# A change to a kernel

A Trainium2 kernel in Tile. Each change is traced through the code before it is run; then its result is given, and at the end why.

## The inputs

From the reference program:

~~~python
kernel_name = 'mk_adj_resnorm_d2_adj_512_7a4ee6'
def setup_inputs(seed: int = 0):
    np.random.seed(seed)
    _w = jnp.asarray
    def _rec_inputs():
        import jax
        import jax.numpy as jnp
        _gk = jax.random.key(seed)
        x = -0.0002928 + 1 * jax.random.normal(jax.random.fold_in(_gk, 1), (128, 128, 512), jnp.float32)
        _a = jax.random.bernoulli(jax.random.fold_in(_gk, 2), 0.125, (128, 128))
        _af = _a.astype(jnp.float32)
        adj = _af
        return x, adj
    x, adj = _rec_inputs()
    def _L0_gnn_setup():
        import jax, jax.numpy as jnp
        import numpy as np
        B, N, D, H = (4, 2048, 512, 8)
        HD = D // H
        key = jax.random.key(seed)
        ks = jax.random.split(key, 10)
        x = jax.random.normal(ks[0], (B, N, D), dtype=jnp.float32)
        adj = (jax.random.uniform(ks[1], (N, N)) < 0.1).astype(jnp.float32)
        s = 1.0 / np.sqrt(D)
        Wq = jax.random.normal(ks[2], (D, D), dtype=jnp.float32) * s
        Wk = jax.random.normal(ks[3], (D, D), dtype=jnp.float32) * s
        Wv = jax.random.normal(ks[4], (D, D), dtype=jnp.float32) * s
        Wo = jax.random.normal(ks[5], (D, D), dtype=jnp.float32) * s
        bq = jnp.zeros((D,), jnp.float32)
        bk = jnp.zeros((D,), jnp.float32)
        bv = jnp.zeros((D,), jnp.float32)
        bo = jnp.zeros((D,), jnp.float32)
        return {'x': x, 'adj': adj, 'Wq': Wq, 'bq': bq, 'Wk': Wk, 'bk': bk, 'Wv': Wv, 'bv': bv, 'Wo': Wo, 'bo': bo}
    _L0_gnn_all = _L0_gnn_setup()
    _L0_gnn_in = {k: v for k, v in _L0_gnn_all.items() if k in ('Wq', 'bq', 'Wk', 'bk', 'Wv', 'bv', 'Wo', 'bo', )}
    del _L0_gnn_all
    def _L1_gnn_setup():
        import jax, jax.numpy as jnp
        import numpy as np
        ALPHA = 0.2
        key = jax.random.key(seed)
        k0, k1, k2, k3 = jax.random.split(key, 4)
        B, N, C, F = (64, 1024, 512, 512)
        x = jax.random.normal(k0, (B, N, C), dtype=jnp.float32)
        W = jax.random.normal(k1, (C, F), dtype=jnp.float32) * (1.414 / np.sqrt(C + F))
        a = jax.random.normal(k2, (2 * F, 1), dtype=jnp.float32) * (1.414 / np.sqrt(2 * F + 1))
        beta = jnp.ones((1,), dtype=jnp.float32)
        mask = (jax.random.uniform(k3, (N, N)) < 0.3).astype(jnp.float32)
        return {'x': x, 'W': W, 'a': a, 'beta': beta, 'mask': mask}
    _L1_gnn_all = _L1_gnn_setup()
    _L1_gnn_in = {k: v for k, v in _L1_gnn_all.items() if k in ('W', 'a', 'beta', )}
    del _L1_gnn_all
    return {
        "x": x,
        "adj": adj,
        "L0_gnn_Wq": _L0_gnn_in["Wq"],
        "L0_gnn_bq": _L0_gnn_in["bq"],
        "L0_gnn_Wk": _L0_gnn_in["Wk"],
        "L0_gnn_bk": _L0_gnn_in["bk"],
        "L0_gnn_Wv": _L0_gnn_in["Wv"],
        "L0_gnn_bv": _L0_gnn_in["bv"],
        "L0_gnn_Wo": _L0_gnn_in["Wo"],
        "L0_gnn_bo": _L0_gnn_in["bo"],
        "L1_gnn_W": _L1_gnn_in["W"],
        "L1_gnn_a": _L1_gnn_in["a"],
        "L1_gnn_beta": _L1_gnn_in["beta"],
    }
~~~

## The kernel

This version passes the check below.

~~~python
from contextlib import ExitStack
import concourse.bass as bass
import concourse.tile as tile
from concourse import mybir
from concourse.masks import make_identity
from concourse._compat import with_exitstack
F32 = mybir.dt.float32
AF = mybir.ActivationFunctionType
ALU = mybir.AluOpType
AX = mybir.AxisListType
P = 128
Q = 32
EPS = 1e-5
ALPHA = 0.2
NEG = 1000000000.0
@with_exitstack
def gnn_two_layers(
    ctx: ExitStack,
    tc: tile.TileContext,
    x: bass.AP,
    adj: bass.AP,
    wq: bass.AP,
    bq: bass.AP,
    wk: bass.AP,
    bk: bass.AP,
    wv: bass.AP,
    bv: bass.AP,
    wo: bass.AP,
    bo: bass.AP,
    w1: bass.AP,
    a1: bass.AP,
    beta: bass.AP,
    out: bass.AP,
):
    nc = tc.nc
    B, N, D = x.shape
    H = 8
    HD = D // H
    NC = D // P
    HP = H // 2
    G = 2
    NG = B // G
    HF = D // 2
    SCALE = 1.0 / HD**0.5
    assert N == P and NC == 2 * G and HP == NC
    cpool = ctx.enter_context(tc.tile_pool(name="const", bufs=1))
    grp = ctx.enter_context(tc.tile_pool(name="grp", bufs=2))
    wk2 = ctx.enter_context(tc.tile_pool(name="wk2", bufs=2))
    st = ctx.enter_context(tc.tile_pool(name="st", bufs=3))
    ps_mm = ctx.enter_context(tc.tile_pool(name="ps_mm", bufs=4, space=bass.MemoryType.PSUM))
    ps_tr = ctx.enter_context(tc.tile_pool(name="ps_tr", bufs=2, space=bass.MemoryType.PSUM))
    ps_sc = ctx.enter_context(tc.tile_pool(name="ps_sc", bufs=1, space=bass.MemoryType.PSUM))
    def load_blocks(g):
        t = grp.tile([P, G, 4, P], F32, tag="xb", name=f"xblk_{g}", bufs=3)
        for a in range(4):
            nc.sync.dma_start(
                out=t[a * Q : (a + 1) * Q].rearrange("r t b d -> r (t b) d"),
                in_=x[g * G : (g + 1) * G, :, a * P : (a + 1) * P].rearrange(
                    "t (b r) d -> r (t b) d", r=Q
                ),
            )
        return t
    def load_x(b):
        t = wk2.tile([P, D], F32, tag="x", name=f"x_{b}", bufs=5)
        nc.sync.dma_start(out=t, in_=x[b])
        return t
    def turned(name):
        return cpool.tile([P, NC, D], F32, tag=name, name=name)
    def load_turned(t, src, cols):
        for a in range(4):
            nc.sync.dma_start(
                out=t[a * Q : (a + 1) * Q, :, cols],
                in_=src[a * P : (a + 1) * P, cols].rearrange("(m c) f -> c m f", c=Q),
            )
    def broadcast(pool, src, n, name):
        t = pool.tile([P, n], F32, tag=name, name=name)
        nc.scalar.dma_start(out=t, in_=src.rearrange("(o n) -> o n", o=1).broadcast_to([P, n]))
        return t
    def column(src, name):
        t = cpool.tile([P, NC], F32, tag=name, name=name)
        nc.scalar.dma_start(out=t, in_=src.rearrange("(c p) -> p c", p=P))
        return t
    wv_sb, wq_sb, wk_sb = turned("wv_sb"), turned("wq_sb"), turned("wk_sb")
    xblk = {0: load_blocks(0)}
    for half in range(2):
        cols = slice(half * HF, (half + 1) * HF)
        load_turned(wq_sb, wq, cols)
        load_turned(wk_sb, wk, cols)
        if half == 0:
            bq_c = column(bq, "bq_c")
            bk_c = column(bk, "bk_c")
    load_turned(wv_sb, wv, slice(0, D))
    adj_sb = cpool.tile([P, N], F32, tag="adj_sb", name="adj_sb")
    nc.scalar.dma_start(out=adj_sb, in_=adj)
    xblk[1] = load_blocks(1)
    xn = {0: load_x(0)}
    bo_b = broadcast(cpool, bo, D, "bo_b")
    bv_c = column(bv, "bv_c")
    beta_b = broadcast(cpool, beta, 1, "beta_b")
    a_b = broadcast(grp, a1.rearrange("f o -> (f o)"), 2 * D, "xb0")
    wo_sb = cpool.tile([P, NC, D], F32, tag="wo_sb", name="wo_sb")
    nc.sync.dma_start(out=wo_sb, in_=wo.rearrange("(c p) f -> p c f", p=P))
    w1_sb = cpool.tile([P, NC, D + 2], F32, tag="w1_sb", name="w1_sb")
    for half in range(2):
        nc.sync.dma_start(
            out=w1_sb[:, :, half * (HF + 2) : half * (HF + 2) + HF],
            in_=w1[:, half * HF : (half + 1) * HF].rearrange("(c p) f -> p c f", p=P),
        )
    ident = cpool.tile([P, P], F32, tag="ident", name="ident")
    make_identity(nc, ident)
    ones = cpool.tile([P, P], F32, tag="ones", name="ones")
    nc.gpsimd.memset(ones, 1.0)
    mhalf = cpool.tile([P, 1], F32, tag="mhalf", name="mhalf")
    nc.gpsimd.memset(mhalf, -0.5)
    amask = cpool.tile([P, N], F32, tag="amask", name="amask")
    nc.vector.tensor_scalar(amask, adj_sb, 1.0, NEG, ALU.subtract, ALU.mult)
    beta_i = cpool.tile([P, P], F32, tag="beta_i", name="beta_i")
    nc.vector.tensor_scalar(beta_i, ident, beta_b, None, ALU.mult)
    W1 = ((0, HF + 2), (HF + 2, HF))
    for c in range(NC):
        for j in range(2):
            col = st.tile([P, 2], F32, tag="wa", name=f"wa_{c}_{j}", bufs=2)
            for half in range(2):
                t = wk2.tile([P, HF], F32, tag="u", name=f"wa_t_{c}_{j}_{half}")
                nc.vector.tensor_tensor(
                    t, w1_sb[:, c, half * (HF + 2) : half * (HF + 2) + HF],
                    a_b[:, j * D + half * HF : j * D + (half + 1) * HF], ALU.mult,
                )
                nc.vector.reduce_sum(col[:, half : half + 1], t, axis=AX.X)
            nc.vector.tensor_tensor(
                w1_sb[:, c, HF + j : HF + j + 1], col[:, 0:1], col[:, 1:2], ALU.add
            )
    xT, qT, kT, vb = {}, {}, {}, {}
    def turn_x(g, t):
        if t == 0:
            xT[g] = grp.tile([P, NC, G * N], F32, tag="xT", name=f"xT_{g}")
        nc.vector.transpose(
            xT[g][:, :, t * N : (t + 1) * N].rearrange("p m (b r) -> p b m r", r=Q),
            xblk[g][:, t].rearrange("p b (m c) -> p b m c", c=Q),
        )
    def stage_a_v(b):
        g, i = divmod(b, G)
        pv = ps_mm.tile([P, D], F32, tag="mm", name=f"pv_{b}")
        for c in range(NC):
            nc.tensor.matmul(
                pv, xT[g][:, c, i * N : (i + 1) * N], wv_sb[:, c, :],
                start=(c == 0), stop=(c == NC - 1),
            )
        t = wk2.tile([P, D], F32, tag="v", name=f"v_{b}", bufs=3)
        nc.scalar.copy(t, pv)
        vb[b] = t
    def stage_a_qk(g, i, w_sb, b_c, tiles, name):
        if i == 0:
            tiles[g] = grp.tile([P, NC, G * N], F32, tag=name, name=f"{name}_{g}")
        pq = ps_mm.tile([P, 2, G * N], F32, tag="mm", name=f"p{name}_{g}_{i}")
        for k in range(2):
            m = 2 * i + k
            for c in range(NC):
                nc.tensor.matmul(
                    pq[:, k, :], w_sb[:, c, m * P : (m + 1) * P], xT[g][:, c, :],
                    start=(c == 0), stop=(c == NC - 1),
                )
        dst = tiles[g][:, 2 * i : 2 * i + 2, :]
        bias = b_c[:, 2 * i : 2 * i + 2]
        nc.vector.tensor_tensor(
            dst, pq, bias.rearrange("p (m o) -> p m o", o=1).broadcast_to([P, 2, G * N]), ALU.add
        )
    attn, xr = {}, {}
    def stage_b_scores(b):
        g, i = divmod(b, G)
        psc = ps_sc.tile([P, 2, HP, N], F32, tag="sc", name=f"psc_{b}")
        rows = slice(i * N, (i + 1) * N)
        for m in range(HP):
            for j in range(2):
                feats = slice(j * HD, (j + 1) * HD)
                nc.tensor.matmul(
                    psc[:, j, m, :], qT[g][feats, m, rows], kT[g][feats, m, rows],
                    start=True, stop=True,
                )
        return psc
    def stage_b_softmax(b, psc):
        s = wk2.tile([P, H, N], F32, tag="s", name=f"s_{b}")
        nc.vector.scalar_tensor_tensor(
            s, psc.rearrange("p j m n -> p (j m) n"), SCALE,
            amask.rearrange("p (o n) -> p o n", o=1).broadcast_to([P, H, N]),
            ALU.mult, ALU.add,
        )
        nmax = st.tile([P, H], F32, tag="nmax", name=f"nmax_{b}")
        nc.vector.tensor_reduce(nmax, s, AX.X, ALU.max, negate=True)
        rsum = st.tile([P, H], F32, tag="rsum", name=f"rsum_{b}")
        for h in range(H):
            nc.scalar.activation(
                s[:, h, :], s[:, h, :], AF.Exp, bias=nmax[:, h : h + 1],
                accum_out=rsum[:, h : h + 1],
            )
        rinv = st.tile([P, H], F32, tag="rinv", name=f"rinv_{b}")
        nc.vector.reciprocal(rinv, rsum)
        nc.gpsimd.tensor_tensor(
            s, s, rinv.rearrange("p (h o) -> p h o", o=1).broadcast_to([P, H, N]), ALU.mult
        )
        attn[b] = s
        r = wk2.tile([P, D], F32, tag="xr", name=f"xr_{b}", bufs=3)
        nc.gpsimd.tensor_tensor(r, xn.pop(b), bo_b, ALU.add)
        xr[b] = r
    attnT, oT, x1 = {}, {}, {}
    def stage_c_transpose(b, half):
        if half == 0:
            attnT[b] = wk2.tile([P, H, N], F32, tag="attnT", name=f"attnT_{b}")
        pt = ps_tr.tile([P, HP, N], F32, tag="tr", name=f"pat_{b}_{half}")
        for m in range(HP):
            nc.tensor.transpose(pt[:, m, :], attn[b][:, half * HP + m, :], ident)
        dst = attnT[b][:, half * HP : (half + 1) * HP, :]
        if half == 0:
            nc.scalar.copy(dst, pt)
        else:
            nc.vector.tensor_copy(dst, pt)
            del attn[b]
    def stage_c_av(b):
        po = ps_mm.tile([P, NC, N], F32, tag="mm", name=f"po_{b}")
        for m in range(HP):
            for j in range(2):
                h = 2 * m + j
                nc.tensor.matmul(
                    po[j * HD : (j + 1) * HD, m, :],
                    vb[b][:, h * HD : (h + 1) * HD],
                    attnT[b][:, j * HP + m, :],
                    start=True, stop=True,
                )
        t = wk2.tile([P, NC, N], F32, tag="oT", name=f"oT_{b}")
        nc.vector.tensor_tensor(
            t, po, bv_c.rearrange("p (m o) -> p m o", o=1).broadcast_to([P, NC, N]), ALU.add
        )
        oT[b] = t
        del attnT[b], vb[b]
    def rstd_of(src, name):
        stats = st.tile([P, nc.vector.BN_STATS_DIM], F32, tag="stats", name=f"stats_{name}")
        nc.vector.bn_stats(stats, src)
        mv = st.tile([P, nc.vector.BN_AGGR_DIM], F32, tag="mv", name=f"mv_{name}")
        nc.vector.bn_aggr(mv, stats)
        ve = st.tile([P, 1], F32, tag="ve", name=f"ve_{name}")
        nc.vector.tensor_scalar(ve, mv[:, 1:2], EPS, None, ALU.add)
        rstd = st.tile([P, 1], F32, tag="rstd", name=f"rstd_{name}")
        nc.gpsimd.tensor_tensor(rstd, ve, mhalf, ALU.pow)
        return mv, rstd
    def stage_c_out(b):
        pw = ps_mm.tile([P, D], F32, tag="mm", name=f"pw_{b}")
        for c in range(NC):
            nc.tensor.matmul(
                pw, oT[b][:, c, :], wo_sb[:, c, :], start=(c == 0), stop=(c == NC - 1)
            )
        y = wk2.tile([P, D], F32, tag="y", name=f"y_{b}")
        nc.vector.tensor_tensor(y, pw, xr[b], ALU.add)
        t = wk2.tile([P, D], F32, tag="x1", name=f"x1_{b}", bufs=5)
        mv, rstd = rstd_of(y, f"c{b}")
        nc.vector.tensor_scalar(t, y, mv[:, 0:1], rstd, ALU.subtract, ALU.mult)
        x1[b] = t
        del oT[b], xr[b]
    x1T, h1, att = {}, {}, {}
    def stage_d_transpose(b):
        pt = ps_tr.tile([P, NC, N], F32, tag="tr", name=f"px1_{b}")
        for c in range(NC):
            nc.tensor.transpose(pt[:, c, :], x1[b][:, c * P : (c + 1) * P], ident)
        t = wk2.tile([P, NC, N], F32, tag="x1T", name=f"x1T_{b}")
        nc.scalar.copy(t, pt)
        x1T[b] = t
    def stage_d_h(b, half):
        if half == 0:
            h1[b] = wk2.tile([P, 2 * (HF + 2)], F32, tag="h1", name=f"h1_{b}", bufs=3)
        t = h1[b]
        at, n = W1[half]
        ph = ps_mm.tile([P, D], F32, tag="mm", name=f"ph_{b}_{half}")
        for c in range(NC):
            nc.tensor.matmul(
                ph[:, :n], x1T[b][:, c, :], w1_sb[:, c, at : at + n],
                start=(c == 0), stop=(c == NC - 1),
            )
        nc.scalar.copy(t[:, at : at + n], ph[:, :n])
        if half == 0:
            d = wk2.tile([P, P], F32, tag="diag", name=f"diag_{b}")
            nc.vector.tensor_scalar(d, ident, t[:, HF + 1 : HF + 2], None, ALU.mult)
            att[b] = d
        else:
            del x1T[b]
    def stage_d_softmax(b):
        s1 = h1[b][:, HF : HF + 1]
        pb = ps_tr.tile([P, N], F32, tag="tr", name=f"pb_{b}")
        nc.tensor.matmul(pb, ones, att.pop(b), start=True, stop=True)
        v = wk2.tile([P, N], F32, tag="ev", name=f"ev_{b}")
        nc.vector.scalar_tensor_tensor(v, pb, s1, adj_sb, ALU.add, ALU.mult)
        e = wk2.tile([P, N], F32, tag="ee", name=f"ee_{b}")
        nc.vector.scalar_tensor_tensor(e, v, ALPHA, v, ALU.mult, ALU.max)
        nmax = st.tile([P, 1], F32, tag="emax", name=f"emax_{b}")
        nc.vector.tensor_reduce(nmax, e, AX.X, ALU.max, negate=True)
        rsum = st.tile([P, 1], F32, tag="esum", name=f"esum_{b}")
        nc.scalar.activation(e, e, AF.Exp, bias=nmax, accum_out=rsum)
        rinv = st.tile([P, 1], F32, tag="einv", name=f"einv_{b}")
        nc.vector.reciprocal(rinv, rsum)
        t = wk2.tile([P, N], F32, tag="att", name=f"att_{b}")
        nc.vector.scalar_tensor_tensor(t, e, rinv, beta_i, ALU.mult, ALU.add)
        att[b] = t
    def stage_f_transpose(b):
        pt = ps_tr.tile([P, N], F32, tag="tr", name=f"pat1_{b}")
        nc.tensor.transpose(pt, att.pop(b), ident)
        t = wk2.tile([P, N], F32, tag="attT1", name=f"attT1_{b}")
        nc.vector.tensor_copy(t, pt)
        att[b] = t
    def stage_f_out(b):
        py = ps_mm.tile([P, D], F32, tag="mm", name=f"py_{b}")
        t = h1.pop(b)
        hv = t.rearrange("p (o n) -> p o n", o=2)[:, :, :HF]
        nc.tensor.matmul(py, att.pop(b), hv, start=True, stop=True)
        ex = wk2.tile([P, D], F32, tag="ex", name=f"ex_{b}")
        nc.scalar.activation(ex, py, AF.Exp)
        u = wk2.tile([P, D], F32, tag="u", name=f"u_{b}")
        nc.vector.scalar_tensor_tensor(u, py, 0.0, x1.pop(b), ALU.max, ALU.add)
        nc.vector.scalar_tensor_tensor(u, ex, 1.0, u, ALU.min, ALU.add)
        mv, rstd = rstd_of(u, f"f{b}")
        nmr = st.tile([P, 1], F32, tag="nmr", name=f"nmr_{b}")
        nc.vector.scalar_tensor_tensor(nmr, mv[:, 0:1], -1.0, rstd, ALU.mult, ALU.mult)
        o = wk2.tile([P, D], F32, tag="o", name=f"o_{b}")
        nc.scalar.activation(o, u, AF.Identity, bias=nmr, scale=rstd)
        nc.sync.dma_start(out=out[b], in_=o)
    def step(b):
        g, i = divmod(b + 1, G)
        a, s = g < NG, 0 <= b < B
        c, d, f = 0 <= b - 1 < B, 0 <= b - 2 < B, 0 <= b - 3 < B
        if i == 0 and g + 2 < NG:
            xblk[g + 2] = load_blocks(g + 2)
        if b >= 0 and b + 1 < B:
            xn[b + 1] = load_x(b + 1)
        if a:
            stage_a_qk(g, i, wq_sb, bq_c, qT, "qT")
        if f:
            stage_f_out(b - 3)
        if d:
            stage_d_transpose(b - 2)
        if a:
            stage_a_qk(g, i, wk_sb, bk_c, kT, "kT")
        if g + 1 < NG:
            turn_x(g + 1, i)
        if c:
            stage_c_transpose(b - 1, 0)
        if d:
            stage_d_h(b - 2, 0)
        if c:
            stage_c_transpose(b - 1, 1)
        if d:
            stage_d_h(b - 2, 1)
        if c:
            stage_c_av(b - 1)
        if s:
            psc = stage_b_scores(b)
        if d:
            stage_d_softmax(b - 2)
        if s:
            stage_b_softmax(b, psc)
            stage_a_v(b)
        if c:
            stage_c_out(b - 1)
        if d:
            stage_f_transpose(b - 2)
    with tc.manual_schedule(engines={mybir.EngineType.PE}):
        for t in range(G):
            turn_x(0, t)
        for b in range(-1, B + 3):
            step(b)
_INS = [
    "x", "adj", "L0_gnn_Wq", "L0_gnn_bq", "L0_gnn_Wk", "L0_gnn_bk", "L0_gnn_Wv", "L0_gnn_bv",
    "L0_gnn_Wo", "L0_gnn_bo", "L1_gnn_W", "L1_gnn_a", "L1_gnn_beta",
]
_OUTS = [((128, 128, 512), "float32")]
def kernel(**inputs):
    import numpy as _np
    import concourse.bacc as _bacc
    import concourse.tile as _tile
    from concourse import mybir as _mybir
    from concourse.bass_utils import run_bass_kernel_spmd as _run
    nc = _bacc.Bacc("TRN2", target_bir_lowering=False, num_devices=1)
    arrays, args = {}, []
    for name in _INS:
        a = _np.ascontiguousarray(inputs[name])
        arrays[f"in_{name}_dram"] = a
        args.append(nc.dram_tensor(f"in_{name}_dram", a.shape, _mybir.dt.from_np(a.dtype), kind="ExternalInput").ap())
    for i, (shape, dtype) in enumerate(_OUTS):
        dt = _mybir.dt.from_np(_np.dtype(dtype))
        args.append(nc.dram_tensor(f"out_{i}_dram", shape, dt, kind="ExternalOutput").ap())
    with _tile.TileContext(nc) as tc:
        gnn_two_layers(tc, *args)
    r = _run(nc, [arrays], core_ids=[0])
    got = tuple(r.results[0][f"out_{i}_dram"] for i in range(len(_OUTS)))
    return got[0]
~~~

## The check

Each version is built for the chip and then run in the instruction-level simulator with its race detector on. The run must end, and the outputs must be finite and agree with the reference within bounds. A version can fail by a data race, a semaphore race, a deadlock, NaN or inf, wrong values, a read of memory that it has not written, or a refusal by the build. The simulator fills memory that was never written with NaN and refuses most reads of bytes that still belong to an earlier tile. Tile gives a tile its slot at its first write; tiles of one tag take their slots in the order in which the code first writes them, while other ready work may be reordered; a deadlock over slots is found when the kernel is built.

## Change 1, to the kernel above

~~~diff
--- before.py
+++ after.py
@@ -100,36 +100,39 @@
     a_b = broadcast(grp, a1.rearrange("f o -> (f o)"), 2 * D, "xb0")
     wo_sb = cpool.tile([P, NC, D], F32, tag="wo_sb", name="wo_sb")
     nc.sync.dma_start(out=wo_sb, in_=wo.rearrange("(c p) f -> p c f", p=P))
-    w1_sb = cpool.tile([P, NC, D + 2], F32, tag="w1_sb", name="w1_sb")
-    for half in range(2):
-        nc.sync.dma_start(
-            out=w1_sb[:, :, half * (HF + 2) : half * (HF + 2) + HF],
-            in_=w1[:, half * HF : (half + 1) * HF].rearrange("(c p) f -> p c f", p=P),
-        )
+    w1_sb = cpool.tile([P, NC, D], F32, tag="w1_sb", name="w1_sb")
+    nc.sync.dma_start(out=w1_sb, in_=w1.rearrange("(c p) f -> p c f", p=P))
     ident = cpool.tile([P, P], F32, tag="ident", name="ident")
     make_identity(nc, ident)
-    ones = cpool.tile([P, P], F32, tag="ones", name="ones")
-    nc.gpsimd.memset(ones, 1.0)
     mhalf = cpool.tile([P, 1], F32, tag="mhalf", name="mhalf")
     nc.gpsimd.memset(mhalf, -0.5)
     amask = cpool.tile([P, N], F32, tag="amask", name="amask")
     nc.vector.tensor_scalar(amask, adj_sb, 1.0, NEG, ALU.subtract, ALU.mult)
     beta_i = cpool.tile([P, P], F32, tag="beta_i", name="beta_i")
     nc.vector.tensor_scalar(beta_i, ident, beta_b, None, ALU.mult)
-    W1 = ((0, HF + 2), (HF + 2, HF))
-    for c in range(NC):
+    wa_row = [cpool.tile([P, D], F32, tag=f"wa_row{j}", name=f"wa_row{j}") for j in range(2)]
+    wa_col = cpool.tile([P, 2, NC], F32, tag="wa_col", name="wa_col")
+    def wa_columns():
         for j in range(2):
-            col = st.tile([P, 2], F32, tag="wa", name=f"wa_{c}_{j}", bufs=2)
-            for half in range(2):
-                t = wk2.tile([P, HF], F32, tag="u", name=f"wa_t_{c}_{j}_{half}")
-                nc.vector.tensor_tensor(
-                    t, w1_sb[:, c, half * (HF + 2) : half * (HF + 2) + HF],
-                    a_b[:, j * D + half * HF : j * D + (half + 1) * HF], ALU.mult,
-                )
-                nc.vector.reduce_sum(col[:, half : half + 1], t, axis=AX.X)
-            nc.vector.tensor_tensor(
-                w1_sb[:, c, HF + j : HF + j + 1], col[:, 0:1], col[:, 1:2], ALU.add
-            )
+            for c in range(NC):
+                t = wk2.tile([P, D], F32, tag="u", name=f"wa_t_{j}_{c}")
+                nc.vector.scalar_tensor_tensor(
+                    t, w1_sb[:, c, :], 1.0, a_b[:, j * D : (j + 1) * D], ALU.mult, ALU.mult,
+                    accum_out=wa_col[:, j, c : c + 1],
+                )
+    def wa_rows():
+        for j in range(2):
+            pt = ps_tr.tile([P, NC, P], F32, tag="tr", name=f"pwa_{j}")
+            for c in range(NC):
+                nc.tensor.transpose(
+                    pt[:, c, :], wa_col[:, j, c : c + 1].broadcast_to([P, P]), ident
+                )
+            mean = st.tile([P, 1], F32, tag="wm", name=f"wa_mean_{j}")
+            row = wa_row[j]
+            nc.vector.tensor_copy(row, pt.rearrange("p c n -> p (c n)"))
+            nc.vector.reduce_sum(mean, row, axis=AX.X)
+            nc.vector.tensor_scalar(mean, mean, 1.0 / D, None, ALU.mult)
+            nc.vector.tensor_scalar(row, row, mean, None, ALU.subtract)
     xT, qT, kT, vb = {}, {}, {}, {}
     def turn_x(g, t):
         if t == 0:
@@ -199,7 +202,7 @@
             s, s, rinv.rearrange("p (h o) -> p h o", o=1).broadcast_to([P, H, N]), ALU.mult
         )
         attn[b] = s
-        r = wk2.tile([P, D], F32, tag="xr", name=f"xr_{b}", bufs=3)
+        r = wk2.tile([P, D], F32, tag="xr", name=f"xr_{b}", bufs=2)
         nc.gpsimd.tensor_tensor(r, xn.pop(b), bo_b, ALU.add)
         xr[b] = r
     attnT, oT, x1 = {}, {}, {}
@@ -250,41 +253,25 @@
             )
         y = wk2.tile([P, D], F32, tag="y", name=f"y_{b}")
         nc.vector.tensor_tensor(y, pw, xr[b], ALU.add)
-        t = wk2.tile([P, D], F32, tag="x1", name=f"x1_{b}", bufs=5)
         mv, rstd = rstd_of(y, f"c{b}")
+        s12 = st.tile([P, 2], F32, tag="s12", name=f"s12_{b}")
+        for j in (1, 0):
+            z = wk2.tile([P, D], F32, tag="u", name=f"ya_{b}_{j}")
+            nc.vector.scalar_tensor_tensor(
+                z, y, 1.0, wa_row[j], ALU.mult, ALU.mult, accum_out=s12[:, j : j + 1]
+            )
+        nc.vector.tensor_scalar(s12, s12, rstd, None, ALU.mult)
+        att[b] = s12
+        t = wk2.tile([P, D], F32, tag="x1", name=f"x1_{b}", bufs=4)
         nc.vector.tensor_scalar(t, y, mv[:, 0:1], rstd, ALU.subtract, ALU.mult)
         x1[b] = t
         del oT[b], xr[b]
-    x1T, h1, att = {}, {}, {}
-    def stage_d_transpose(b):
-        pt = ps_tr.tile([P, NC, N], F32, tag="tr", name=f"px1_{b}")
-        for c in range(NC):
-            nc.tensor.transpose(pt[:, c, :], x1[b][:, c * P : (c + 1) * P], ident)
-        t = wk2.tile([P, NC, N], F32, tag="x1T", name=f"x1T_{b}")
-        nc.scalar.copy(t, pt)
-        x1T[b] = t
-    def stage_d_h(b, half):
-        if half == 0:
-            h1[b] = wk2.tile([P, 2 * (HF + 2)], F32, tag="h1", name=f"h1_{b}", bufs=3)
-        t = h1[b]
-        at, n = W1[half]
-        ph = ps_mm.tile([P, D], F32, tag="mm", name=f"ph_{b}_{half}")
-        for c in range(NC):
-            nc.tensor.matmul(
-                ph[:, :n], x1T[b][:, c, :], w1_sb[:, c, at : at + n],
-                start=(c == 0), stop=(c == NC - 1),
-            )
-        nc.scalar.copy(t[:, at : at + n], ph[:, :n])
-        if half == 0:
-            d = wk2.tile([P, P], F32, tag="diag", name=f"diag_{b}")
-            nc.vector.tensor_scalar(d, ident, t[:, HF + 1 : HF + 2], None, ALU.mult)
-            att[b] = d
-        else:
-            del x1T[b]
+    att, zT = {}, {}
     def stage_d_softmax(b):
-        s1 = h1[b][:, HF : HF + 1]
+        s12 = att.pop(b)
+        s1 = s12[:, 0:1]
         pb = ps_tr.tile([P, N], F32, tag="tr", name=f"pb_{b}")
-        nc.tensor.matmul(pb, ones, att.pop(b), start=True, stop=True)
+        nc.tensor.transpose(pb, s12[:, 1:2].broadcast_to([P, P]), ident)
         v = wk2.tile([P, N], F32, tag="ev", name=f"ev_{b}")
         nc.vector.scalar_tensor_tensor(v, pb, s1, adj_sb, ALU.add, ALU.mult)
         e = wk2.tile([P, N], F32, tag="ee", name=f"ee_{b}")
@@ -304,11 +291,22 @@
         t = wk2.tile([P, N], F32, tag="attT1", name=f"attT1_{b}")
         nc.vector.tensor_copy(t, pt)
         att[b] = t
+    def stage_f_aggregate(b):
+        pz = ps_mm.tile([P, NC, N], F32, tag="mm", name=f"pz_{b}")
+        t = att.pop(b)
+        for c in range(NC):
+            nc.tensor.matmul(
+                pz[:, c, :], x1[b][:, c * P : (c + 1) * P], t, start=True, stop=True
+            )
+        zT[b] = wk2.tile([P, NC, N], F32, tag="zT", name=f"zT_{b}")
+        nc.scalar.copy(zT[b], pz)
     def stage_f_out(b):
         py = ps_mm.tile([P, D], F32, tag="mm", name=f"py_{b}")
-        t = h1.pop(b)
-        hv = t.rearrange("p (o n) -> p o n", o=2)[:, :, :HF]
-        nc.tensor.matmul(py, att.pop(b), hv, start=True, stop=True)
+        z = zT.pop(b)
+        for c in range(NC):
+            nc.tensor.matmul(
+                py, z[:, c, :], w1_sb[:, c, :], start=(c == 0), stop=(c == NC - 1)
+            )
         ex = wk2.tile([P, D], F32, tag="ex", name=f"ex_{b}")
         nc.scalar.activation(ex, py, AF.Exp)
         u = wk2.tile([P, D], F32, tag="u", name=f"u_{b}")
@@ -323,46 +321,46 @@
     def step(b):
         g, i = divmod(b + 1, G)
         a, s = g < NG, 0 <= b < B
-        c, d, f = 0 <= b - 1 < B, 0 <= b - 2 < B, 0 <= b - 3 < B
+        c, f = 0 <= b - 1 < B, 0 <= b - 2 < B
         if i == 0 and g + 2 < NG:
             xblk[g + 2] = load_blocks(g + 2)
         if b >= 0 and b + 1 < B:
             xn[b + 1] = load_x(b + 1)
+        if c:
+            stage_c_av(b - 1)
+        if s:
+            psc = stage_b_scores(b)
+        if f:
+            stage_f_aggregate(b - 2)
+        if s:
+            stage_b_softmax(b, psc)
+            stage_a_v(b)
+        if b == 1:
+            wa_rows()
+        if c:
+            stage_c_out(b - 1)
+        if f:
+            stage_f_out(b - 2)
         if a:
             stage_a_qk(g, i, wq_sb, bq_c, qT, "qT")
-        if f:
-            stage_f_out(b - 3)
-        if d:
-            stage_d_transpose(b - 2)
+        if c:
+            stage_d_softmax(b - 1)
+        if s:
+            stage_c_transpose(b, 0)
         if a:
             stage_a_qk(g, i, wk_sb, bk_c, kT, "kT")
         if g + 1 < NG:
             turn_x(g + 1, i)
+        if b == 0:
+            wa_columns()
+        if s:
+            stage_c_transpose(b, 1)
         if c:
-            stage_c_transpose(b - 1, 0)
-        if d:
-            stage_d_h(b - 2, 0)
-        if c:
-            stage_c_transpose(b - 1, 1)
-        if d:
-            stage_d_h(b - 2, 1)
-        if c:
-            stage_c_av(b - 1)
-        if s:
-            psc = stage_b_scores(b)
-        if d:
-            stage_d_softmax(b - 2)
-        if s:
-            stage_b_softmax(b, psc)
-            stage_a_v(b)
-        if c:
-            stage_c_out(b - 1)
-        if d:
-            stage_f_transpose(b - 2)
+            stage_f_transpose(b - 1)
     with tc.manual_schedule(engines={mybir.EngineType.PE}):
         for t in range(G):
             turn_x(0, t)
-        for b in range(-1, B + 3):
+        for b in range(-1, B + 2):
             step(b)
 _INS = [
     "x", "adj", "L0_gnn_Wq", "L0_gnn_bq", "L0_gnn_Wk", "L0_gnn_bk", "L0_gnn_Wv", "L0_gnn_bv",
~~~

### Trace

1. The diff, hunk by hunk.
 - Setup: `w1_sb` becomes [P, NC, D] with one DMA. `ones`, `W1` and tag `wa` go. `wa_row0/1`, `wa_col`, `wa_columns()` (tag `u`) and `wa_rows()` (PSUM tag `tr`, `st` tag `wm`) arrive.
 - `xr` goes from 3 buffers to 2.
 - `stage_c_out`: adds `s12`, two `u` tiles with `accum_out`, and a store into `att[b]`; `x1` goes from 5 buffers to 4.
 - `stage_d_transpose` and `stage_d_h` go, with tags `x1T`, `h1` and `diag`. `stage_d_softmax` transposes a broadcast column.
 - `stage_f_aggregate` is new (PSUM `mm`, SBUF `zT`); `stage_f_out` runs four accumulating matmuls.
 - `step`: the whole order is changed and the loop ends at `B + 2`; `g, i = divmod(b + 1, G)` stays.

2. Does the folded algebra hold? `wa_col[p, j, c]` is the sum over f of w1[c*128+p, f]*a_j[f]. `x1` is (y - mean)*rstd, so x1·wa equals rstd * sum of y*(wa - mean(wa)). `wa_rows` subtracts exactly that mean (sum times 1/D), and `s12` is multiplied by `rstd`. The algebra agrees.

3. Does the aggregate have the right orientation? The stationary operand is `x1[b][:, c*P:(c+1)*P]` [j, d], and the moving one is `t` = attT [j, i]. The output is [d, i], the transpose of att·x1. Then `z[:, c, :]` as stationary against `w1_sb[:, c, :]` gives [i, f], summed over four c. `beta_i` is inside att, so the beta term is carried too. Each `pz` chunk is 128 columns with start and stop at once; four chunks fill 2 KiB, one bank, and none accumulates across another's start. Closed.

4. Are the broadcast transposes legal? `wa_col[:, j, c:c+1].broadcast_to([P, P])` is an SBUF fp32 operand with free step 0 and 128 partitions. The output row n, column p holds wa[p], which is the wanted row replica. For `pb`, column j of every row holds s2[j], as the old `ones` times diagonal product gave. The Trainium skill (TensorE page) gives out = in.T @ identity, consistent with this.

5. Who writes `wa_col` and `wa_row` before they are read? `wa_columns()` is traced at step 0 and reads `w1_sb` and `a_b`, both loaded in the preamble. `wa_rows()` is traced at step 1, before `stage_c_out(0)` in that step, the first reader of `wa_row`. Each of the eight accumulator columns is written. Closed.

6. Can slots cycle? PSUM: `mm` 4 banks, `tr` 2, `sc` 4096 bytes = 2 banks; total 8, unchanged. At step 1, `tr` takes `pwa_0`, `pwa_1` after `pat_0_0`, `pat_0_1`, whose evacuations depend only on earlier work. `xr`: `xr_1` is written at step 1 before `stage_c_out(0)` reads `xr_0`; two are live, and two slots exist. `x1`: `x1_b` lives from step b+1 to step b+2, so at most two are live in four slots. `u`: each tile's readers are traced before the second next first write. `zT`, `s12` and `attnT` have at most two live. No cycle appears.

7. Space shrinks: `x1T`, `h1`, `diag`, `ones`, one `x1` and one `xr` leave, while `wa_row` (4096 bytes), `zT` (4096) and small tiles enter. No sum is needed.

8. Do the dictionary names survive? `att[b-1]` is set in `stage_c_out(b-1)`, popped and reset in `stage_d_softmax(b-1)`, replaced by `stage_f_transpose(b-1)`, and popped by `stage_f_aggregate` at the next step. `att` is defined later in the function than `stage_c_out`, but before any call. At b = 129, `f` is 127, so the last output is stored. Closed.

9. Now the reordered `step` against its producers. `stage_a_v(b)` reads `xT[g]`; for b = 0, `xT[0]` is complete through the two `turn_x(0, t)` before the loop. `stage_c_transpose(b, 0)` follows `stage_b_softmax(b)` in the same step, and `stage_c_av(b - 1)` uses `attnT` and `vb` of the step before. Good.

10. Is `qT[g]` whole when `stage_b_scores(b)` reads it? Writers: `m = 2 * i + k`, `dst = tiles[g][:, 2 * i : 2 * i + 2, :]`. Thus a call with i = 0 writes blocks 0 and 1, and one with i = 1 writes blocks 2 and 3.
 - Step -1: divmod(0, 2) = (0, 0). Blocks 0, 1 of `qT_0` and `kT_0` are written.
 - Step 0: divmod(1, 2) = (0, 1). The new order is `stage_b_scores(0)`, softmax, `stage_a_v(0)`, and only then `stage_a_qk(0, 1, wq_sb, ...)` and the k call.
 - `stage_b_scores(0)` loops `for m in range(HP)` with HP = 4, reading `qT[0][feats, m, rows]` and `kT[0][feats, m, rows]` at m = 2 and 3.
 Nothing has written those blocks at that point in the code.

11. Could scheduling save it? PE is under `manual_schedule`, so the score matmuls precede the projections for i = 1 in PE order. Dependencies come from access history: a read traced before the write yields a write-after-read edge, making the later vector add wait for the scores. The old `step` put both `stage_a_qk` calls ahead of the scores, and that order is gone. The tile already has its slot from the blocks 0, 1 write, so no slot fault intervenes; the read reaches bytes never written.

12. Middle and last trips: at b = 2, step 1 writes blocks 0, 1 of group 1 and step 2 writes blocks 2, 3 after `stage_b_scores(2)`. From g = 2, the slot is reused, and those bytes belong to group g-2's tile. Odd b is sound: step 1 reads group 0, complete after step 0. Step 126 = (63, 1) repeats the fault. Every even batch is affected.

13. Weighing: space, slots, algebra and bank use close. The read in step 10 is certain on every schedule and occurs at the first scores, batch 0. NaN would follow from it only downstream. The forecast is a read of never-written `qT_0`/`kT_0` blocks 2 and 3.

Verdict before the run: it reads memory that it has not written, or goes out of bounds (chance of passing: 3 in 100).

### Result

The version read memory that it had not written, or went out of bounds.

~~~text
RuntimeError: Attempt to read data for sbuf tensor qT_0_153 (id: 30) accessed memory that's uninitialized
~~~

## Trying a fix

Step 10 found it: the uninitialized read of `qT_0_153` is `stage_b_scores(0)` taking blocks 2 and 3. Both projection calls, q and k, must finish one step before an even batch. Shifting their index by one keeps the new order, but needs each `xT` whole earlier too.

~~~diff
--- before.py
+++ after.py
@@ -320,5 +320,5 @@
         nc.sync.dma_start(out=out[b], in_=o)
     def step(b):
-        g, i = divmod(b + 1, G)
+        g, i = divmod(b + 2, G)
         a, s = g < NG, 0 <= b < B
         c, f = 0 <= b - 1 < B, 0 <= b - 2 < B
@@ -350,6 +350,7 @@
         if a:
             stage_a_qk(g, i, wk_sb, bk_c, kT, "kT")
-        if g + 1 < NG:
-            turn_x(g + 1, i)
+        if i == G - 1 and g + 1 < NG:
+            for t in range(G):
+                turn_x(g + 1, t)
         if b == 0:
             wa_columns()
@@ -361,5 +362,5 @@
         for t in range(G):
             turn_x(0, t)
-        for b in range(-1, B + 2):
+        for b in range(-2, B + 2):
             step(b)
 _INS = [
~~~

Steps -2 and -1 now fill `qT_0` and `kT_0`; steps 2g-2 and 2g-1 fill group g before batch 2g. Both turns of `xT_{g+1}` come at step 2g-1, after `stage_a_v(2g-1)`, the last reader of `xT_{g-1}`, so two slots suffice. `xblk` keeps three slots. No space is added. The remaining risk is a fault in the folded softmax or the broadcast transposes that the first read hid. Chance of passing: 86 in 100.

The patched version passed the check.

The run confirms that projecting one trip earlier, with both turns of `xT` joined, passes the check; the patched version was not run on a chip. It cures the fault: each group is whole before its first scores. "must finish one step before" is too strong: both calls could stand ahead of `stage_b_scores(b)` in the same step. The patch gives up spreading the turns over two trips. No hunk was tested alone.

## Why change 1 failed

The deciding rule comes from the code and the message: bytes that a matmul reads must be written earlier in program order than the read. Before the change, both `stage_a_qk` calls stood ahead of the scores in `step`.

A chip (not run) would likely be harmed: the code has the scores of each even batch use leftover SBUF bytes for half the heads' queries and keys, and nothing in the code checks for it.

The trace in hindsight. The forecast was right, and by the real cause. Step 10 decided it; step 11 closed the escape through scheduling, and step 12's recurrence recounts correctly: `divmod(127, 2)` is (63, 1). The message does not reach `kT_0`, where the same read follows from the code. The patched version keeps the folded `wa_row` algebra, the broadcast transposes and the aggregate, so the check accepts those parts of steps 2 to 5. It also keeps the order of the stages, but its projections and the second of each group's two turns in `step` run on another trip, so step 6's slot counts are tested only in that form.

To carry over. When a software-pipelined step is reordered and a tile is filled in parts over several trips, list which blocks each trip writes and check that each block is written, in program order, before the first read that takes it; a consumer that loops over all blocks needs the last part too.
